# A change to a kernel

A Trainium2 kernel in raw Bass. Each change is traced through the code before it is run; then its result is given, and at the end why.

## The inputs

From the reference program:

~~~python
kernel_name = 'mk_gnn_ffn_d1_gnn_r64_27c195'
_drawn_inputs = setup_inputs
def setup_inputs(seed: int=0):
    np.random.seed(seed)
    _w = jnp.asarray
    def _rec_inputs():
        import jax
        import jax.numpy as jnp
        _gk = jax.random.key(seed)
        x = -0.0003713 + 1 * jax.random.normal(jax.random.fold_in(_gk, 1), (50000, 256), jnp.float32)
        src = jax.random.randint(jax.random.fold_in(_gk, 2), (25000,), 0, 50000, jnp.int32)
        dst = jax.random.randint(jax.random.fold_in(_gk, 3), (25000,), 0, 50000, jnp.int32)
        _o = jnp.argsort(dst, stable=True)
        src = src[_o]
        dst = dst[_o]
        edge_weight = 0.00107675 + 0.999702 * jax.random.normal(jax.random.fold_in(_gk, 12), (25000,), jnp.float32)
        return (x, src, dst, edge_weight)
    x, src, dst, edge_weight = _rec_inputs()
    def _L0_gnn_setup():
        import jax, jax.numpy as jnp
        import numpy as np
        N = 50000
        NNZ = 12500
        D = 256
        key = jax.random.key(seed)
        k1, k2, k3, k4 = jax.random.split(key, 4)
        m = jax.random.normal(k1, (N, D), dtype=jnp.float32)
        row = jnp.sort(jax.random.randint(k2, (NNZ,), 0, N))
        col = jax.random.randint(k3, (NNZ,), 0, N)
        vals = jax.random.normal(k4, (NNZ,), dtype=jnp.float32)
        return {'m': m, 'row': row, 'col': col, 'vals': vals}
    _L0_gnn_all = _L0_gnn_setup()
    _L0_gnn_in = {k: v for k, v in _L0_gnn_all.items() if k in ()}
    del _L0_gnn_all
    def _L0_ffn_setup():
        import math
        import jax, jax.numpy as jnp
        import numpy as np
        CAPACITY_FACTOR = 1.25
        key = jax.random.key(seed)
        ks = jax.random.split(key, 5)
        B, L, D, F, E = (8, 128, 256, 1024, 8)
        h = jax.random.normal(ks[0], (B, L, D), dtype=jnp.float32)
        gate_w = jax.random.normal(ks[1], (D, E), dtype=jnp.float32) * 0.02
        gate_b = jnp.zeros((E,), dtype=jnp.float32)
        w1 = jax.random.normal(ks[2], (E, D, F), dtype=jnp.float32) * (1.0 / math.sqrt(D))
        b1 = jnp.zeros((E, F), dtype=jnp.float32)
        w2 = jax.random.normal(ks[3], (E, F, D), dtype=jnp.float32) * (1.0 / math.sqrt(F))
        b2 = jnp.zeros((E, D), dtype=jnp.float32)
        return {'h': h, 'gate_w': gate_w, 'gate_b': gate_b, 'w1': w1, 'b1': b1, 'w2': w2, 'b2': b2}
    _L0_ffn_all = _L0_ffn_setup()
    _L0_ffn_in = {k: v for k, v in _L0_ffn_all.items() if k in ('gate_w', 'gate_b', 'w1', 'b1', 'w2', 'b2')}
    del _L0_ffn_all
    return {'x': x, 'src': src, 'dst': dst, 'edge_weight': edge_weight, 'L0_ffn_gate_w': _L0_ffn_in['gate_w'], 'L0_ffn_gate_b': _L0_ffn_in['gate_b'], 'L0_ffn_w1': _L0_ffn_in['w1'], 'L0_ffn_b1': _L0_ffn_in['b1'], 'L0_ffn_w2': _L0_ffn_in['w2'], 'L0_ffn_b2': _L0_ffn_in['b2']}
def setup_inputs(seed=0):
    import zlib
    import numpy as np
    out = dict(_drawn_inputs(seed))
    spreads = {'L0_ffn_gate_b': (0.0, 0.1), 'L0_ffn_b1': (0.0, 0.742), 'L0_ffn_b2': (0.0, 0.524)}
    factors = {}
    for name, (base, spread) in spreads.items():
        noise = np.random.default_rng([zlib.crc32(name.encode()), seed]).standard_normal(out[name].shape)
        drawn = base * np.exp(spread * noise) if base else spread * noise
        out[name] = jnp.asarray(drawn.astype(out[name].dtype))
    for name, factor in factors.items():
        out[name] = (out[name] * factor).astype(out[name].dtype)
    return out
~~~

## The kernel

This version passes the check below. Parts that the changes do not touch are left out, as marked.

~~~python
import math
from contextlib import ExitStack
import concourse.bass as bass
from concourse import mybir
ALU = mybir.AluOpType
ACT = mybir.ActivationFunctionType
AX = mybir.AxisListType
F32 = mybir.dt.float32
F32R = mybir.dt.float32r
F16 = mybir.dt.float16
I32 = mybir.dt.int32
U8 = mybir.dt.uint8
P = 128
G = 8
STEP = G * P
EPS = 1e-5
# ... lines 17 to 23 stand in the diff
    def inc(self):
        self.n += 1
        return 1
    def now(self):
        return self.base + self.n
HOLD = 6
INPUTS = 3
def steps(eng, total, unroll, body):
    for r in range(unroll):
        body(0, r)
    with eng.Fori(1, total // unroll) as i:
        for r in range(unroll):
            body(i, r)
    for r in range(total % unroll):
        body(total // unroll, r)
def edge_and_constants(nc, ctx, t):
    x, src, dst, weight = t["x"], t["src"], t["dst"], t["weight"]
    agg = t["agg"]
    N, D = x.shape
    M = src.shape[0]
    S = -(-M // STEP)
    LAST = S - 1
    REPEATED = S * STEP - M
    assert REPEATED < STEP and LAST % HOLD == 0
    def base_of(i, r):
        return M - STEP if (isinstance(i, int) and HOLD * i + r == LAST) else i * (HOLD * STEP) + r * STEP
    def sb(name, shape, dt):
        return ctx.enter_context(nc.sbuf_tensor(name, shape, dt))
    def sem(name):
        return ctx.enter_context(nc.semaphore(name))
    zeros = sb("zeros16", [P, 16 * D], F16)
    src_row = sb("src_row", [P, INPUTS, STEP], I32)
# ... lines 56 to 63 left out
    earlier = sb("earlier", [P, 2, G, P], F16)
    stats = sb("e_stats", [P, G, 6], F32)
    mv = sb("e_mv", [P, 2, G, 2], F32)
    std = sb("e_std", [P, 2, G], F32)
    rstd = sb("e_rstd", [P, 2, G], F32)
    offset = sb("e_offset", [P, 2, G], F32)
# ... lines 70 to 74 left out
    shift = sb("shift", [P, G], F32)
    target = sb("target", [P, HOLD, G], I32)
    ones, before, ident, eps = t["ones"], t["before"], t["ident"], t["eps"]
    ps_sum = ctx.enter_context(nc.psum_tensor("ps_sum", [P, G, D], F32))
    ps_cnt = ctx.enter_context(nc.psum_tensor("ps_cnt", [P, 512], F32))
    weights_loaded = sem("weights_loaded")
    set_up = sem("set_up")
    pool_set = sem("pool_set")
# ... lines 83 to 87 left out
    stats_ready = sem("e_stats_ready")
    std_ready = sem("e_std_ready")
# ... lines 90 to 96 left out
    step = sem("e_step")
    BANKS = G * D // 512
    PER_BANK = G // BANKS
    AHEAD = HOLD - 1
    turn = lambda i, r: (HOLD // INPUTS) * i + r // INPUTS
# ... lines 102 to 105 left out
    with nc.Block() as block:
        @block.sync
        def _(sp):
            def load(i, r):
                s, h = HOLD * i + r, r % INPUTS
                if not (isinstance(i, int) and s < INPUTS):
                    sp.wait_ge(edge_done, s + 1 - INPUTS)
                b = base_of(i, r)
                sp.dma_start(dst_col[:, h, :], row_view(dst[bass.ds(b, STEP)])).then_inc(idx_loaded[h], 16)
                sp.dma_start(src_col[:, h, :], row_view(src[bass.ds(b, STEP)])).then_inc(idx_loaded[h], 16)
                sp.dma_start(w_col[:, h, :], row_view(weight[bass.ds(b, STEP)])).then_inc(idx_loaded[h], 16)
                sp.dma_start(src_row[:, h, :], src[bass.ds(b, STEP)].partition_broadcast(P))\
                    .then_inc(idx_loaded[h], 16)
            steps(sp, S, HOLD, load)
            w1, w2, raw = t["w1"], t["w2"], t["raw"]
            WF = raw.shape[1] // 2
# ... lines 122 to 195 left out
            def body(i, r):
                s, h, q = HOLD * i + r, r % 2, r % INPUTS
                zero(i)
                act.wait_ge(stats_ready, s + 1)
                act.activation(std[:, h, :], mv[:, h, :, 1], ACT.Sqrt, bias=eps[:, 0:1]).then_inc(std_ready, 1)
                zero(i)
                act.wait_ge(scale_ready, s + 1)
                if not (isinstance(i, int) and s < 2):
                    act.wait_ge(msg_ready, s - 1)
                for c in range(G):
                    last = act.activation(norm16[:, h, c, :], rows[:, q, c, :], ACT.Identity,
                                          bias=offset[:, h, c:c + 1], scale=rstd[:, h, c:c + 1])
                last.then_inc(norm_done, 1)
                if not (isinstance(i, int) and i == 0):
                    act.wait_ge(added[r], 16 * G * i)
                for b in range(BANKS):
                    zero(i)
                    act.wait_ge(summed, BANKS * s + b + 1)
                    part = slice(b * PER_BANK, (b + 1) * PER_BANK)
                    act.activation(sums[:, r, part, :], ps_sum[:, part, :], ACT.Copy).then_inc(sums_out, 1)
# ... lines 216 to 218 left out
        def _(v):
# ... lines 220 to 225 left out
            SET, PER = 1, 6
# ... lines 227 to 231 left out
            def body(i, r):
# ... lines 233 to 237 left out
                v.wait_ge(gathered[q], 16 * G * (turn(i, r) + 1))
                for c in range(G):
                    last = v.bn_stats(stats[:, c, :], rows[:, q, c, :])
                last.then_inc(step, n.inc())
                v.wait_ge(step, n.now())
                v.nop(nofuse=True)
                for c in range(G):
                    last = v.bn_aggr(mv[:, h, c, :], stats[:, c, :])
                last.then_inc(stats_ready, 1)
                v.tensor_copy(w32[:, h, :], w16[:, h, :])
                v.tensor_tensor(shift[:], spare[:], srcf[:, h, :], ALU.subtract).then_inc(step, n.inc())
                if isinstance(i, int) and s == LAST and REPEATED:
                    assert REPEATED % G == 0
                    v.wait_ge(step, n.now())
                    v.memset(w32[0:REPEATED // G, h, :], 0.0).then_inc(step, 1)
                    n.base += 1
                if not (isinstance(i, int) and s < 2):
                    v.wait_ge(summed, BANKS * (s - 1))
                masks(h, q, range(G // 2))
                v.wait_ge(std_ready, s + 1)
                v.reciprocal(rstd[:, h, :], std[:, h, :]).then_inc(step, n.inc())
                masks(h, q, range(G // 2, G // 2 + 1))
                v.wait_ge(step, n.now())
                v.scalar_tensor_tensor(out=offset[:, h, :], in0=mv[:, h, :, 0], scalar=-1.0, in1=rstd[:, h, :],
                                       op0=ALU.mult, op1=ALU.mult).then_inc(scale_ready, 1)
                masks(h, q, range(G // 2 + 1, G)).then_inc(step, n.inc())
                v.wait_ge(step, n.now())
                for c in range(G):
                    last = v.tensor_tensor(earlier[:, h, c, :],
                                           same[:, h, c, :].rearrange("j (p a) -> j a p", a=G)[:, c, :],
                                           before[:], ALU.mult)
                last.then_inc(masks_ready, 1)
                v.wait_ge(norm_done, s + 1)
                for c in range(G):
                    last = v.tensor_scalar(msg[:, h, c, :], norm16[:, h, c, :], w32[:, h, c:c + 1], None, ALU.mult)
                last.then_inc(msg_ready, 1)
                v.wait_ge(counted, s + 1)
                v.scalar_tensor_tensor(out=shift[:], in0=ps_cnt[:, 0:G], scalar=0.5, in1=shift[:],
                                       op0=ALU.is_gt, op1=ALU.mult).then_inc(step, n.inc())
                v.wait_ge(step, n.now())
                if not (isinstance(i, int) and i == 0):
                    v.wait_ge(added[r], 16 * G * i)
                v.tensor_tensor(target[:, r, :], shift[:], srcf[:, h, :], ALU.add).then_inc(edge_done, 1)
                assert n.n == PER, n.n
            steps(v, S, HOLD, body)
        @block.tensor
        def _(pe):
            def body(i, r):
# ... lines 286 to 288 left out
                if not (isinstance(i, int) and s == 0):
                    pe.wait_ge(edge_done, s)
                for c in range(G):
                    for b in range(c):
                        pe.matmul(ps_cnt[:, c:c + 1], seen(b, c), ones[:, 0:1], start=(b == 0), stop=False)
                    last = pe.matmul(ps_cnt[:, c:c + 1], earlier[:, h, c, :], ones[:, 0:1],
                                     start=(c == 0), stop=True)
                last.then_inc(counted, 1)
                pe.wait_ge(msg_ready, s + 1)
                for k in range(BANKS):
                    if not (isinstance(i, int) and s == 0):
                        pe.wait_ge(sums_out, BANKS * (s - 1) + k + 1)
                    for c in range(k * PER_BANK, (k + 1) * PER_BANK):
                        for b in range(G):
                            last = pe.matmul(ps_sum[:, c, :], seen(b, c), msg[:, h, b, :],
                                             start=(b == 0), stop=(b == G - 1))
                    last.then_inc(summed, 1)
            steps(pe, S, HOLD, body)
def route_tokens(nc, ctx, t):
    x, agg, slots, out = t["x"], t["agg"], t["slots"], t["out"]
    gate_w, gate_b = t["gate_w"], t["gate_b"]
    N, D = x.shape
# ... lines 311 to 386 stand in the diff
    gated = sem("gated")
    hot_ready = sem("hot_ready")
    ranked = sem("ranked")
    slot_ready = sem("slot_ready")
# ... lines 391 to 399 stand in the diff
            sp.dma_start(gw[:], gate_w.rearrange("(k p) e -> p k e", p=P)).then_inc(consts, 16)
# ... lines 401 to 441 stand in the diff
            pool.affine_select(out=fresh[:], in_=fresh[:], compare_op=ALU.is_ge, fill=0.0, base=-REPEATED,
# ... lines 443 to 450 stand in the diff
                        out=slots[:, :], out_offset=bass.IndirectOffsetOnAxis(ap=slot_i[:, r, g:g + 1], axis=0),
                        in_=rec[:, r, g, :], in_offset=None, bounds_check=E * QUEUE - 1, oob_is_err=False,
                    ).then_inc(sent[r], 16)
            steps(pool, S, RING, body)
            for r in range(RING):
# ... lines 456 to 668 stand in the diff
            v.scalar_tensor_tensor(out=halves[:], in0=halves[:], scalar=2.0, in1=count[:],
                                   op0=ALU.add, op1=ALU.subtract).then_inc(step, n.inc())
# ... lines 671 to 689 stand in the diff
            v.tensor_copy(half_unit[:], wholes[:])
# ... lines 691 to 698 stand in the diff
    first_unit, first_row, first_blank = t["first_unit"], t["first_row"], t["first_blank"]
    half_unit, half_row = t["half_unit"], t["half_row"]
    E, D, F = w1.shape
    N = out.shape[0]
    W = slots.shape[1]
    QUEUE, UNIT, UMAX = t["QUEUE"], t["UNIT"], t["UMAX"]
    KD, KF = D // P, F // P
    SUB = UNIT // P
    WF = KD * F
    assert KF * D == WF and E >= 6 and E % 2 == 0
    BLANK = UNIT + UNIT // 2
    HUGE = 1e4
    LEAD, KEEP = 2, 4
    def sb(name, shape, dt):
        return ctx.enter_context(nc.sbuf_tensor(name, shape, dt))
    def sem(name):
        return ctx.enter_context(nc.semaphore(name))
    raw, whi, wlo = t["raw"], t["whi"], t["wlo"]
    b1r = sb("b1r", [E * KF, P], F32)
    b1c = sb("b1c", [P, E * KF], F32)
    b1e = sb("b1e", [P, KF], F32)
    b2b = sb("b2b", [P, E, D], F32)
    b2e = sb("b2e", [P, D], F32)
    rec = sb("u_rec", [P, SUB, W], F32)
    own = sb("own_rec", [P, 2, SUB, W], F32)
    x1 = sb("u_x1", [P, SUB, D], F32)
    keep = sb("keep", [P, KEEP, SUB, D], F32)
    blank = sb("blank", [P, BLANK // P, W], F32)
    token = sb("u_token", [P, SUB], I32)
    hn = sb("hn", [P, SUB, D], F32)
    xhi = sb("xhi", [P, KD, UNIT], F32R)
# ... lines 730 to 740 left out
    ident = t["ident"]
    ps_T = ctx.enter_context(nc.psum_tensor("u_T", [P, KD, UNIT], F32))
    ps_H = ctx.enter_context(nc.psum_tensor("u_H", [P, 2, UNIT], F32))
    ps_Y = ctx.enter_context(nc.psum_tensor("u_Y", [P, SUB, 512], F32))
# ... lines 745 to 754 left out
    split = sem("split")
# ... lines 756 to 762 left out
    turned = sem("u_turned")
# ... lines 764 to 772 left out
    kept = sem("u_kept")
    step = sem("u_step")
# ... lines 775 to 795 left out
    with nc.Block() as block:
# ... lines 797 to 805 left out
            def load(u, row):
                sp.dma_start(rec[:], slots[bass.ds(row, UNIT), :].rearrange("(s p) w -> p s w", p=P))\
                    .then_inc(rec_loaded, 16)
# ... lines 809 to 850 left out
            pool.sem_inc(split, SEED["split"])
# ... lines 852 to 894 left out
            act.sem_inc(kept, SEED["kept"])
# ... lines 896 to 929 left out
        def _(v):
# ... lines 931 to 938 left out
            PER = 6
            def normalise(u):
                v.wait_ge(gathered, 16 * SUB * (u + 1))
                v.tensor_copy(own[:, u % 2], rec[:])
                if not isinstance(u, int):
                    v.wait_ge(turned, u)
                for s in range(SUB):
                    last = v.tensor_scalar(hn[:, s, :], x1[:, s, :], rec[:, s, MEAN:MEAN + 1],
                                           rec[:, s, RSTD:RSTD + 1], ALU.subtract, ALU.mult)
                last.then_inc(hn_ready, 1)
# ... lines 949 to 1036 left out
def build_program(nc, x, src, dst, edge_weight, gate_w, gate_b, w1, b1, w2, b2, out):
    N, D = x.shape
    E = gate_w.shape[1]
    C = max(1, math.ceil(CAPACITY_FACTOR * N / E))
    UNIT = 4 * P
    UMAX = -(-C // UNIT)
    QUEUE = (UMAX + 1) * UNIT
    W = LOGIT + E
    AGG = -(-(N + STEP) // (16 * P)) * (16 * P)
    t = dict(x=x, src=src, dst=dst, weight=edge_weight, gate_w=gate_w, gate_b=gate_b, w1=w1, b1=b1,
             w2=w2, b2=b2, out=out, C=C, QUEUE=QUEUE, UNIT=UNIT, UMAX=UMAX)
    t["agg"] = nc.dram_tensor("agg", (AGG, D), F16, kind="Internal").ap()
    t["slots"] = nc.dram_tensor("slots", (E * QUEUE, W), F32, kind="Internal").ap()
    with ExitStack() as outer:
        t["ident"] = outer.enter_context(nc.sbuf_tensor("ident", [P, P], F32))
        t["before"] = outer.enter_context(nc.sbuf_tensor("before", [P, P], F16))
        t["ones"] = outer.enter_context(nc.sbuf_tensor("ones", [P, P], F16))
        t["eps"] = outer.enter_context(nc.sbuf_tensor("eps", [P, 1], F32))
# ... lines 1055 to 1058 left out
        t["raw"] = outer.enter_context(nc.sbuf_tensor("raw", [P, 2 * WF], F32))
        with ExitStack() as ctx:
            edge_and_constants(nc, ctx, t)
        t["whi"] = outer.enter_context(nc.sbuf_tensor("whi", [P, 2, 2 * WF], F32R))
        t["wlo"] = outer.enter_context(nc.sbuf_tensor("wlo", [P, 2, 2 * WF], F32R))
# ... lines 1064 to 1083 left out
~~~

## The check

Each version is built for the chip and then run in the instruction-level simulator with its race detector on. The run must end, and the outputs must be finite and agree with the reference within bounds. A version can fail by a data race, a semaphore race, a deadlock, NaN or inf, wrong values, a read of memory that it has not written, or a refusal by the build. The simulator fills memory that was never written with NaN and refuses most reads of bytes that still belong to an earlier tile.

## Change 1, to the kernel above

~~~diff
--- before.py
+++ after.py
@@ -17,7 +17,8 @@
 CAPACITY_FACTOR = 1.25
 FLAG = float(1 << 20)
 MEAN, RSTD, TOKEN, LOGIT = 0, 1, 2, 3
-RING = 4
+RING = 8
+AGGS = 4
 class Count:
     def __init__(self, base):
         self.base, self.n = base, 0
@@ -311,76 +312,82 @@
     E = gate_w.shape[1]
     KD = D // P
     W = slots.shape[1]
-    C, QUEUE = t["C"], t["QUEUE"]
+    C, QUEUE, UNIT, UMAX = t["C"], t["QUEUE"], t["UNIT"], t["UMAX"]
     S = -(-N // STEP)
     LAST = S - 1
     REPEATED = S * STEP - N
-    assert LAST % RING == 0
+    assert LAST % RING == 0 and RING % AGGS == 0 and S // RING >= 2
     def base_of(i, r):
         s = RING * i + r
         return N - STEP if (isinstance(i, int) and s == LAST) else i * (RING * STEP) + r * STEP
+    def before_of(i, r, back):
+        return (i, r - back) if r >= back else (i - 1, r - back + RING)
     def sb(name, shape, dt):
         return ctx.enter_context(nc.sbuf_tensor(name, shape, dt))
     def sem(name):
         return ctx.enter_context(nc.semaphore(name))
-    xt = sb("xt", [P, 2, G, D], F32)
-    at = sb("at", [P, 2, G, D], F16)
     x1 = sb("x1", [P, RING, G, D], F32)
+    at = sb("at", [P, AGGS, G, D], F16)
     rec = sb("rec", [P, RING, G, W], F32)
     h = sb("h", [P, 2, G, D], F32)
     hT = sb("hT", [P, G * KD, P], F32)
     gw = sb("gw", [P, KD, E], F32)
     gb = sb("gb", [P, E], F32)
+    ident16 = sb("ident16", [P, P], F16)
     stats = sb("t_stats", [P, G, 6], F32)
-    mv = sb("t_mv", [P, 2, G, 2], F32)
     std = sb("t_std", [P, 2, G], F32)
     shift = sb("t_shift", [P, 2, G], F32)
     token_i = sb("token_i", [P, G], I32)
-    token = sb("token", [P, G], F32)
+    token = sb("token", [P, 2, G], F32)
+    stride = sb("stride", [P, 1], F32)
+    repeat = sb("repeat", [P, 1], F32)
     expert_i = sb("expert_i", [P, E], I32)
     expert = sb("expert", [P, E], F32)
     prefer = sb("prefer", [P, E], F32)
-    limit = sb("limit", [P, E], F32)
     fresh = sb("fresh", [P, G], F16)
+    stale = sb("stale", [P, G], F32)
     upto = sb("upto", [P, P], F16)
-    lg = sb("lg", [P, G, E], F32)
     cand = sb("cand", [P, G, E], F32)
     top = sb("top", [P, G], F32)
-    best = sb("best", [P, G], F32)
+    best = sb("best", [P, 2, G], F32)
     hot = sb("hot", [P, 2, G, E], F16)
     place = sb("place", [P, 2, G + 1, E], F32)
-    kept_hot = sb("kept_hot", [P, G, E], F32)
     own = sb("own", [P, G, E], F32)
-    kept = sb("kept", [P, G], F32)
     where = sb("where", [P, G], F32)
+    full = sb("full", [P, G], F32)
     slot_i = sb("slot_i", [P, RING, G], I32)
     ones, before, ident, eps = t["ones"], t["before"], t["ident"], t["eps"]
-    ps_T = ctx.enter_context(nc.psum_tensor("ps_T", [P, G * KD, P], F32))
+    ps_A = ctx.enter_context(nc.psum_tensor("ps_A", [P, G, D], F32))
+    ps_T = ctx.enter_context(nc.psum_tensor("ps_T", [P, 2, 4, P], F32))
     ps_L = ctx.enter_context(nc.psum_tensor("ps_L", [P, 512], F32))
     ps_R = ctx.enter_context(nc.psum_tensor("ps_R", [P, 512], F32))
-    logits = ps_L[:, 0:G * E].rearrange("p (g e) -> p g e", g=G)
-    ranks = ps_R[:, 0:(G + 1) * E].rearrange("p (g e) -> p g e", g=G + 1)
-    bound_i = sb("bound_i", [1, E, t["UMAX"]], I32)
+    logits = ps_L[:, 0:2 * G * E].rearrange("p (b g e) -> p b g e", b=2, g=G)
+    ranks = ps_R[:, 0:2 * (G + 1) * E].rearrange("p (b g e) -> p b g e", b=2, g=G + 1)
+    bound_i = sb("bound_i", [1, E, UMAX], I32)
     filled = sb("filled", [1, E], F32)
     queued = sb("queued", [1, E], F32)
-    over = sb("over", [1, E, t["UMAX"]], F32)
+    over = sb("over", [1, E, UMAX], F32)
+    beyond = sb("beyond", [1, E, UMAX], F32)
     count = sb("count", [1, E], F32)
+    wholes = sb("wholes", [1, E], F32)
+    halves = sb("halves", [1, E], F32)
     begin = sb("begin", [1, E + 1], F32)
     offset = sb("offset", [1, E], F32)
-    beyond = sb("beyond", [1, E, t["UMAX"]], F32)
-    wholes = sb("wholes", [1, E], F32)
-    halves = sb("halves", [1, E], F32)
     half_at = sb("half_at", [1, E], F32)
     first_unit, first_row, first_blank = t["first_unit"], t["first_row"], t["first_blank"]
     half_unit, half_row = t["half_unit"], t["half_row"]
     consts = sem("t_consts")
     split = sem("t_split")
     pool_set = sem("t_pool_set")
-    loaded = [sem(f"t_loaded{r}") for r in range(2)]
+    vector_set = sem("t_vector_set")
+    x_loaded = [sem(f"x_loaded{r}") for r in range(RING)]
+    agg_loaded = [sem(f"agg_loaded{r}") for r in range(AGGS)]
+    agg_up = sem("agg_up")
     x1_ready = sem("x1_ready")
     stats_ready = sem("t_stats_ready")
     std_ready = sem("t_std_ready")
     norm_ready = sem("norm_ready")
+    token_next = sem("token_next")
     h_ready = sem("h_ready")
     turned = sem("turned")
     hT_ready = sem("hT_ready")
@@ -391,9 +398,12 @@
     out_written = [sem(f"out_written{r}") for r in range(RING)]
     sent = [sem(f"sent{r}") for r in range(RING)]
     step = sem("t_step")
-    step_b = sem("t_step_b")
+    scaled = sem("t_scaled")
+    chosen = sem("t_chosen")
+    placed = sem("t_placed")
     BANKS = G * KD * P // 512
     PER_BANK = G * KD // BANKS
+    LEAD = 3
     with nc.Block() as block:
         @block.sync
         def _(sp):
@@ -401,41 +411,37 @@
             sp.dma_start(gb[:], gate_b.partition_broadcast(P)).then_inc(consts, 16)
             def load(i, r):
                 s = RING * i + r
-                if not (isinstance(i, int) and s < 2):
-                    sp.wait_ge(x1_ready, s - 1)
                 b = base_of(i, r)
-                sp.dma_start(xt[:, r % 2], x[bass.ds(b, STEP), :].rearrange("(p g) d -> p g d", g=G))\
-                    .then_inc(loaded[r % 2], 16)
-                sp.dma_start(at[:, r % 2], agg[bass.ds(b, STEP), :].rearrange("(p g) d -> p g d", g=G))\
-                    .then_inc(loaded[r % 2], 16)
-            def store(i, r, b):
+                if not (isinstance(i, int) and s < AGGS):
+                    sp.wait_ge(agg_up, s + 1 - AGGS)
+                sp.dma_start(at[:, r % AGGS], agg[bass.ds(b, STEP), :].rearrange("(p g) d -> p g d", g=G))\
+                    .then_inc(agg_loaded[r % AGGS], 16)
+                if not (isinstance(i, int) and i == 0):
+                    sp.wait_ge(out_written[r], 16 * i)
+                    sp.wait_ge(h_ready, BANKS * (s + 1 - RING))
+                sp.dma_start(x1[:, r], x[bass.ds(b, STEP), :].rearrange("(p g) d -> p g d", g=G))\
+                    .then_inc(x_loaded[r], 16)
+            def store(i, r):
                 sp.wait_ge(x1_ready, RING * i + r + 1)
-                sp.dma_start(out[bass.ds(b, STEP), :].rearrange("(p g) d -> p g d", g=G), x1[:, r])\
+                sp.dma_start(out[bass.ds(base_of(i, r), STEP), :].rearrange("(p g) d -> p g d", g=G), x1[:, r])\
                     .then_inc(out_written[r], 16)
-            load(0, 0)
-            for r in range(1, RING):
-                load(0, r)
-                store(0, r - 1, base_of(0, r - 1))
-            with sp.Fori(1, S // RING) as i:
-                for r in range(RING):
-                    load(i, r)
-                    if r:
-                        store(i, r - 1, base_of(i, r - 1))
-                    else:
-                        store(i - 1, RING - 1, base_of(i - 1, RING - 1))
+            def body(i, r):
+                if not (isinstance(i, int) and RING * i + r < LEAD):
+                    store(*before_of(i, r, LEAD))
+                load(i, r)
+            steps(sp, S, RING, body)
             n = S // RING
-            load(n, 0)
-            store(n - 1, RING - 1, base_of(n - 1, RING - 1))
+            for back in range(LEAD - 1, 0, -1):
+                store(*before_of(n, 0, back))
             sp.wait_ge(out_written[RING - 1], 16 * n)
-            store(n, 0, base_of(n, 0))
+            store(n, 0)
             for r in range(RING):
                 sp.wait_ge(out_written[r], 16 * (n + (r == 0)))
         @block.gpsimd
         def _(pool):
             pool.iota(token_i[:], [[1, G]], base=0, channel_multiplier=G).then_inc(pool_set, 1)
             pool.iota(expert_i[:], [[1, E]], base=0, channel_multiplier=0).then_inc(pool_set, 1)
-            pool.iota(bound_i[:], [[0, E], [t["UNIT"], t["UMAX"]]], base=0, channel_multiplier=0)\
-                .then_inc(pool_set, 1)
+            pool.iota(bound_i[:], [[0, E], [UNIT, UMAX]], base=0, channel_multiplier=0).then_inc(pool_set, 1)
             pool.memset(fresh[:], 1.0).then_inc(pool_set, 1)
             pool.memset(upto[:], 1.0).then_inc(pool_set, 1)
             pool.wait_ge(pool_set, 5)
@@ -443,8 +449,14 @@
                                pattern=[[1, G]], channel_multiplier=G).then_inc(pool_set, 1)
             pool.affine_select(out=upto[:], in_=upto[:], compare_op=ALU.is_ge, fill=0.0, base=0,
                                pattern=[[1, P]], channel_multiplier=-1).then_inc(pool_set, 1)
+            raw, whi, wlo = t["raw"], t["whi"], t["wlo"]
+            pool.tensor_copy(whi[:, 0, :], raw[:]).then_inc(split, 1)
+            pool.wait_ge(split, 1)
+            pool.tensor_tensor(wlo[:, 0, :], raw[:], whi[:, 0, :].bitcast(F32), ALU.subtract).then_inc(split, 1)
             def body(i, r):
-                pool.wait_ge(slot_ready, RING * i + r + 1)
+                s = RING * i + r
+                pool.wait_ge(slot_ready, s + 1)
+                pool.wait_ge(token_next, s + 1)
                 pool.nop(nofuse=True)
                 for g in range(G):
                     pool.indirect_dma_start(
@@ -456,213 +468,250 @@
                 pool.wait_ge(sent[r], 16 * G * (S // RING + (r < S % RING)))
         @block.scalar
         def _(act):
+            act.wait_ge(vector_set, 1)
+            def deviation(i, r):
+                s = RING * i + r
+                act.wait_ge(stats_ready, s + 1)
+                act.activation(std[:, r % 2, :], rec[:, r, :, RSTD], ACT.Sqrt, bias=eps[:, 0:1])\
+                    .then_inc(std_ready, 1)
+            def number(i, r):
+                s = RING * i + r
+                q = r % 2
+                last_step = isinstance(i, int) and s == LAST
+                if not (isinstance(i, int) and i == 0):
+                    act.wait_ge(sent[r], 16 * G * i)
+                if not (isinstance(i, int) and s == 0):
+                    act.wait_ge(token_next, s)
+                act.activation(rec[:, r, :, TOKEN].bitcast(I32), token[:, q, :], ACT.Identity,
+                               bias=repeat[:, 0:1] if last_step else 0.0)
+                act.activation(token[:, 1 - q, :], token[:, q, :], ACT.Identity, bias=stride[:, 0:1])\
+                    .then_inc(token_next, 1)
             def body(i, r):
                 s = RING * i + r
                 q = r % 2
-                act.wait_ge(stats_ready, s + 1)
-                act.activation(std[:, q, :], mv[:, q, :, 1], ACT.Sqrt, bias=eps[:, 0:1]).then_inc(std_ready, 1)
+                number(i, r)
                 act.wait_ge(norm_ready, s + 1)
                 if not (isinstance(i, int) and s < 2):
                     act.wait_ge(turned, BANKS * (s - 1))
                 act.nop(nofuse=True)
+                def normalise(k):
+                    for g in range(k * G // BANKS, (k + 1) * G // BANKS):
+                        last = act.activation(h[:, q, g, :], x1[:, r, g, :], ACT.Identity,
+                                              bias=shift[:, q, g:g + 1], scale=rec[:, r, g, RSTD:RSTD + 1])
+                    last.then_inc(h_ready, 1)
                 def copy(k):
                     if k == 0 and not (isinstance(i, int) and s < 1):
                         act.wait_ge(gated, s)
                     act.wait_ge(turned, BANKS * s + k + 1)
                     part = slice(k * PER_BANK, (k + 1) * PER_BANK)
-                    act.activation(hT[:, part, :], ps_T[:, part, :], ACT.Copy).then_inc(hT_ready, 1)
-                for k in range(BANKS):
-                    for g in range(k * G // BANKS, (k + 1) * G // BANKS):
-                        last = act.activation(h[:, q, g, :], x1[:, r, g, :], ACT.Identity,
-                                              bias=shift[:, q, g:g + 1], scale=rec[:, r, g, RSTD:RSTD + 1])
-                    last.then_inc(h_ready, 1)
-                    if k:
-                        copy(k - 1)
-                copy(BANKS - 1)
+                    act.activation(hT[:, part, :], ps_T[:, k % 2], ACT.Copy).then_inc(hT_ready, 1)
+                normalise(0)
+                normalise(1)
+                copy(0)
+                normalise(2)
+                copy(1)
+                if not (isinstance(i, int) and s == LAST):
+                    deviation(*((i, r + 1) if r + 1 < RING else (i + 1, 0)))
+                normalise(3)
+                copy(2)
+                copy(3)
+            deviation(0, 0)
             steps(act, S, RING, body)
         @block.tensor
         def _(pe):
+            def aggregate(i, r):
+                s = RING * i + r
+                pe.wait_ge(agg_loaded[r % AGGS], 16 * ((RING // AGGS) * i + r // AGGS + 1))
+                if not (isinstance(i, int) and s == 0):
+                    pe.wait_ge(x1_ready, s)
+                for g in range(G):
+                    last = pe.matmul(ps_A[:, g, :], ident16[:], at[:, r % AGGS, g, :], start=True, stop=True)
+                last.then_inc(agg_up, 1)
             def rank(i, r):
                 s = RING * i + r
                 q = r % 2
                 pe.wait_ge(hot_ready, s + 1)
-                if not (isinstance(i, int) and s < 1):
-                    pe.wait_ge(slot_ready, s)
+                if not (isinstance(i, int) and s < 2):
+                    pe.wait_ge(slot_ready, s - 1)
                 for g in range(G):
-                    pe.matmul(ranks[:, 0:g + 1, :], before[:], hot[:, q, g, :].unsqueeze(1).broadcast_to([P, g + 1, E]),
+                    pe.matmul(ranks[:, q, 0:g + 1, :], before[:],
+                              hot[:, q, g, :].unsqueeze(1).broadcast_to([P, g + 1, E]),
                               start=(g == 0), stop=False, skip_group_check=True)
                 for g in range(G - 1):
-                    pe.matmul(ranks[:, g + 1:G, :], upto[:],
+                    pe.matmul(ranks[:, q, g + 1:G, :], upto[:],
                               hot[:, q, g, :].unsqueeze(1).broadcast_to([P, G - 1 - g, E]),
                               start=False, stop=False, skip_group_check=True)
                 for g in range(G):
-                    last = pe.matmul(ranks[:, G, :], ones[:], hot[:, q, g, :],
+                    last = pe.matmul(ranks[:, q, G, :], ones[:], hot[:, q, g, :],
                                      start=False, stop=(g == G - 1), skip_group_check=True)
                 last.then_inc(ranked, 1)
-            def gate(s, k, i):
+            def gate(i, r, k):
+                s = RING * i + r
+                q = r % 2
                 pe.wait_ge(hT_ready, BANKS * s + k + 1)
-                if not (isinstance(i, int) and isinstance(s, int) and s < 1):
-                    pe.wait_ge(hot_ready, s)
-                else:
-                    pe.wait_ge(consts, 32)
+                if k == 0:
+                    if not (isinstance(i, int) and s < 2):
+                        pe.wait_ge(hot_ready, s - 1)
+                    pe.matmul(logits[:, q], ident[:], gb[:].unsqueeze(1).broadcast_to([P, G, E]),
+                              start=True, stop=False, skip_group_check=True)
                 for g in range(k * G // BANKS, (k + 1) * G // BANKS):
                     for kd in range(KD):
-                        last = pe.matmul(logits[:, g, :], hT[:, g * KD + kd, :], gw[:, kd, :],
-                                         start=(kd == 0), stop=(kd == KD - 1))
+                        last = pe.matmul(logits[:, q, g, :], hT[:, g * KD + kd, :], gw[:, kd, :],
+                                         start=False, stop=(kd == KD - 1), skip_group_check=True)
                 if k == BANKS - 1:
                     last.then_inc(gated, 1)
+            def turn(i, r, k):
+                s = RING * i + r
+                q = r % 2
+                pe.wait_ge(h_ready, BANKS * s + k + 1)
+                if not (isinstance(i, int) and s < 1 and k < 2):
+                    pe.wait_ge(hT_ready, BANKS * s + k - 1)
+                for n in range(PER_BANK):
+                    g, kd = divmod(k * PER_BANK + n, KD)
+                    last = pe.transpose(ps_T[:, k % 2, n, :], h[:, q, g, kd * P:(kd + 1) * P], ident[:])
+                last.then_inc(turned, 1)
             def body(i, r):
                 s = RING * i + r
-                q = r % 2
-                for k in range(BANKS):
-                    pe.wait_ge(h_ready, BANKS * s + k + 1)
-                    if not (isinstance(i, int) and s < 1):
-                        pe.wait_ge(hT_ready, BANKS * (s - 1) + k + 1)
-                    for n in range(k * PER_BANK, (k + 1) * PER_BANK):
-                        g, kd = divmod(n, KD)
-                        last = pe.transpose(ps_T[:, n, :], h[:, q, g, kd * P:(kd + 1) * P], ident[:])
-                    last.then_inc(turned, 1)
-                    if k == 1 and not (isinstance(i, int) and s < 1):
-                        rank(*((i, r - 1) if r else (i - 1, RING - 1)))
-                    if k:
-                        gate(s, k - 1, i)
-                gate(s, BANKS - 1, i)
+                if not (isinstance(i, int) and s == LAST):
+                    aggregate(*((i, r + 1) if r + 1 < RING else (i + 1, 0)))
+                turn(i, r, 0)
+                turn(i, r, 1)
+                gate(i, r, 0)
+                turn(i, r, 2)
+                gate(i, r, 1)
+                turn(i, r, 3)
+                gate(i, r, 2)
+                if not (isinstance(i, int) and s == 0):
+                    rank(*before_of(i, r, 1))
+                gate(i, r, 3)
+            pe.wait_ge(vector_set, 1)
+            pe.wait_ge(consts, 32)
+            aggregate(0, 0)
             steps(pe, S, RING, body)
-            rank(LAST // RING, 0)
+            rank(S // RING, 0)
         @block.vector
         def _(v):
+            v.tensor_copy(ident16[:], ident[:])
+            v.memset(stride[:], float(STEP))
+            v.memset(repeat[:], -float(REPEATED))
+            v.memset(place[:, 1, G, :], 0.0)
             v.wait_ge(pool_set, 7)
-            v.tensor_copy(token[:], token_i[:])
+            v.tensor_scalar(stale[:], fresh[:], -FLAG, FLAG, ALU.mult, ALU.add)
             v.tensor_copy(expert[:], expert_i[:]).then_inc(step, 1)
             v.wait_ge(step, 1)
-            v.tensor_scalar(prefer[:], expert[:], -1.0, float(E), ALU.mult, ALU.add)
-            v.tensor_scalar(limit[:], expert[:], float(QUEUE), float(C), ALU.mult, ALU.add)
-            v.tensor_scalar(place[:, 1, G, :], expert[:], float(QUEUE), None, ALU.mult).then_inc(step, 1)
+            v.tensor_scalar(prefer[:], expert[:], -1.0, float(E), ALU.mult, ALU.add).then_inc(step, 1)
             v.wait_ge(step, 2)
-            v.wait_ge(consts, 32)
-            SET, PER_A, PER_B, CHOICE = 2, 4, 12, 6
-            def steps_before(i, r, back):
-                return (i, r - back) if r >= back else (i - 1, r - back + RING)
-            def statistics(i, r, n):
-                s = RING * i + r
-                q = r % 2
-                last_step = isinstance(i, int) and s == LAST
-                v.wait_ge(loaded[q], 32 * ((RING // 2) * i + r // 2 + 1))
-                if not (isinstance(i, int) and i == 0):
-                    v.wait_ge(sent[r], 16 * G * i)
-                    v.wait_ge(out_written[r], 16 * i)
-                v.tensor_tensor(x1[:, r], xt[:, q], at[:, q], ALU.add).then_inc(x1_ready, 1)
-                if not (isinstance(i, int) and s < 2):
-                    slot(*steps_before(i, r, 2), Count((s - 2) * PER_B + CHOICE))
+            v.tensor_copy(token[:, 0, :], token_i[:]).then_inc(vector_set, 1)
+            SET = 2
+            def add(i, r):
+                s = RING * i + r
+                v.wait_ge(agg_up, s + 1)
+                v.wait_ge(x_loaded[r], 16 * (i + 1))
+                v.tensor_tensor(x1[:, r], ps_A[:], x1[:, r], ALU.add).then_inc(x1_ready, 1)
+            def statistics(i, r):
+                s = RING * i + r
                 v.wait_ge(x1_ready, s + 1)
                 for g in range(G):
                     last = v.bn_stats(stats[:, g, :], x1[:, r, g, :])
-                last.then_inc(step, n.inc())
-                if last_step:
-                    v.tensor_scalar(token[:], token[:], -float(REPEATED), None, ALU.add).then_inc(step, n.inc())
-                else:
-                    v.engine_nop().then_inc(step, n.inc())
-                v.wait_ge(step, n.now())
+                last.then_inc(step, 1)
+                if not (isinstance(i, int) and i == 0):
+                    v.wait_ge(sent[r], 16 * G * i)
+                v.wait_ge(step, s + (1 + SET))
                 v.nop(nofuse=True)
                 for g in range(G):
-                    last = v.bn_aggr(mv[:, q, g, :], stats[:, g, :])
+                    last = v.bn_aggr(rec[:, r, g, MEAN:RSTD + 1], stats[:, g, :])
                 last.then_inc(stats_ready, 1)
-            def scales(i, r, n):
+            def scales(i, r):
                 s = RING * i + r
                 q = r % 2
-                v.tensor_copy(rec[:, r, :, TOKEN].bitcast(I32), token[:]).then_inc(step, n.inc())
-                v.wait_ge(step, n.now())
-                v.tensor_scalar(token[:], token[:], float(STEP), None, ALU.add)
-                v.tensor_copy(rec[:, r, :, MEAN], mv[:, q, :, 0])
                 v.wait_ge(std_ready, s + 1)
-                v.reciprocal(rec[:, r, :, RSTD], std[:, q, :]).then_inc(step, n.inc())
-                v.wait_ge(step, n.now())
-                v.scalar_tensor_tensor(out=shift[:, q, :], in0=mv[:, q, :, 0], scalar=-1.0,
-                                       in1=rec[:, r, :, RSTD], op0=ALU.mult, op1=ALU.mult)\
-                    .then_inc(norm_ready, 1)
-                assert n.n == PER_A, n.n
-            def choice(i, r, n):
+                v.reciprocal(rec[:, r, :, RSTD], std[:, q, :]).then_inc(scaled, 1)
+                v.wait_ge(scaled, s + 1)
+                if not (isinstance(i, int) and s < 2):
+                    v.wait_ge(h_ready, BANKS * (s - 1))
+                v.scalar_tensor_tensor(out=shift[:, q, :], in0=rec[:, r, :, MEAN], scalar=-1.0,
+                                       in1=rec[:, r, :, RSTD], op0=ALU.mult, op1=ALU.mult).then_inc(norm_ready, 1)
+            def choice(i, r):
                 s = RING * i + r
                 q = r % 2
+                n = Count(s * 4)
                 last_step = isinstance(i, int) and s == LAST
                 v.wait_ge(gated, s + 1)
-                v.tensor_tensor(lg[:], logits, gb[:].unsqueeze(1).broadcast_to([P, G, E]), ALU.add)\
-                    .then_inc(step_b, n.inc())
-                v.wait_ge(step_b, n.now())
-                v.tensor_reduce(top[:], lg[:], AX.X, ALU.max).then_inc(step_b, n.inc())
-                v.wait_ge(step_b, n.now())
+                v.tensor_reduce(top[:], logits[:, q], AX.X, ALU.max).then_inc(chosen, n.inc())
+                v.wait_ge(chosen, n.now())
                 less = rec[:, r, :, LOGIT:LOGIT + E]
-                v.tensor_tensor(less, lg[:], top[:].unsqueeze(2).broadcast_to([P, G, E]), ALU.subtract)\
-                    .then_inc(step_b, n.inc())
-                v.wait_ge(step_b, n.now())
+                v.tensor_tensor(less, logits[:, q], top[:].unsqueeze(2).broadcast_to([P, G, E]), ALU.subtract)\
+                    .then_inc(chosen, n.inc())
+                v.wait_ge(chosen, n.now())
                 v.scalar_tensor_tensor(out=cand[:], in0=less, scalar=0.0,
                                        in1=prefer[:].unsqueeze(1).broadcast_to([P, G, E]),
-                                       op0=ALU.is_equal, op1=ALU.mult).then_inc(step_b, n.inc())
-                v.wait_ge(step_b, n.now())
-                v.tensor_reduce(best[:], cand[:], AX.X, ALU.max).then_inc(step_b, n.inc())
-                v.wait_ge(step_b, n.now())
+                                       op0=ALU.is_equal, op1=ALU.mult).then_inc(chosen, n.inc())
+                v.wait_ge(chosen, n.now())
+                v.tensor_reduce(best[:, q, :], cand[:], AX.X, ALU.max).then_inc(chosen, n.inc())
+                v.wait_ge(chosen, n.now())
+                assert n.n == 4
+                first = own[:] if last_step else hot[:, q]
+                pick = v.tensor_tensor(first, cand[:], best[:, q, :].unsqueeze(2).broadcast_to([P, G, E]), ALU.is_equal)
                 if last_step:
-                    v.tensor_tensor(own[:], cand[:], best[:].unsqueeze(2).broadcast_to([P, G, E]), ALU.is_equal)\
-                        .then_inc(step_b, n.inc())
-                    v.wait_ge(step_b, n.now())
-                    v.tensor_tensor(hot[:, q], own[:], fresh[:].unsqueeze(2).broadcast_to([P, G, E]), ALU.mult)\
-                        .then_inc(hot_ready, 1)
-                else:
-                    v.tensor_tensor(hot[:, q], cand[:], best[:].unsqueeze(2).broadcast_to([P, G, E]), ALU.is_equal)\
-                        .then_inc(hot_ready, 1)
-                    v.engine_nop().then_inc(step_b, n.inc())
-            def slot(i, r, n):
+                    pick.then_inc(chosen, 1)
+                    v.wait_ge(chosen, n.now() + 1)
+                    pick = v.tensor_tensor(hot[:, q], own[:], fresh[:].unsqueeze(2).broadcast_to([P, G, E]), ALU.mult)
+                pick.then_inc(hot_ready, 1)
+            def slot(i, r):
                 s = RING * i + r
                 q = r % 2
+                n = Count(s * 4)
+                last_step = isinstance(i, int) and s == LAST
                 v.wait_ge(ranked, s + 1)
                 v.wait_ge(hot_ready, s + 1)
-                v.tensor_tensor(place[:, q], ranks, place[:, 1 - q, G, :].unsqueeze(1).broadcast_to([P, G + 1, E]),
-                                ALU.add).then_inc(step_b, n.inc())
-                v.wait_ge(step_b, n.now())
-                v.tensor_tensor(kept_hot[:], place[:, q, 0:G, :], limit[:].unsqueeze(1).broadcast_to([P, G, E]),
-                                ALU.is_lt)
-                v.tensor_tensor(own[:], place[:, q, 0:G, :], hot[:, q], ALU.mult).then_inc(step_b, n.inc())
-                v.wait_ge(step_b, n.now())
-                v.tensor_tensor(kept_hot[:], kept_hot[:], hot[:, q], ALU.mult).then_inc(step_b, n.inc())
-                v.tensor_reduce(where[:], own[:], AX.X, ALU.add).then_inc(step_b, n.inc())
-                v.wait_ge(step_b, n.now())
-                v.tensor_reduce(kept[:], kept_hot[:], AX.X, ALU.add).then_inc(step_b, n.inc())
-                v.wait_ge(step_b, n.now())
-                v.scalar_tensor_tensor(out=where[:], in0=kept[:], scalar=-FLAG, in1=where[:],
-                                       op0=ALU.mult, op1=ALU.add).then_inc(step_b, n.inc())
-                v.wait_ge(step_b, n.now())
-                v.tensor_scalar(slot_i[:, r, :], where[:], FLAG, None, ALU.add).then_inc(slot_ready, 1)
-                assert n.n == PER_B - CHOICE, n.n
+                v.tensor_tensor(place[:, q], ranks[:, q],
+                                place[:, 1 - q, G, :].unsqueeze(1).broadcast_to([P, G + 1, E]),
+                                ALU.add).then_inc(placed, n.inc())
+                v.wait_ge(placed, n.now())
+                v.tensor_tensor(own[:], place[:, q, 0:G, :], hot[:, q], ALU.mult).then_inc(placed, n.inc())
+                v.wait_ge(placed, n.now())
+                v.tensor_reduce(where[:], own[:], AX.X, ALU.add).then_inc(placed, n.inc())
+                v.wait_ge(placed, n.now())
+                v.tensor_scalar(full[:], where[:], float(C), FLAG, ALU.is_ge, ALU.mult)
+                v.scalar_tensor_tensor(out=where[:], in0=best[:, q, :], scalar=-float(QUEUE), in1=where[:],
+                                       op0=ALU.mult, op1=ALU.add).then_inc(placed, n.inc())
+                v.wait_ge(placed, n.now())
+                assert n.n == 4
+                if last_step:
+                    v.tensor_tensor(full[:], full[:], stale[:], ALU.add).then_inc(placed, 1)
+                    v.wait_ge(placed, n.now() + 1)
+                v.scalar_tensor_tensor(out=slot_i[:, r, :], in0=where[:], scalar=float(E * QUEUE), in1=full[:],
+                                       op0=ALU.add, op1=ALU.add).then_inc(slot_ready, 1)
             def body(i, r):
                 s = RING * i + r
-                a = Count(s * PER_A + SET)
-                statistics(i, r, a)
-                scales(i, r, a)
+                add(i, r)
+                statistics(i, r)
+                if not (isinstance(i, int) and s < 2):
+                    slot(*before_of(i, r, 2))
+                scales(i, r)
                 if not (isinstance(i, int) and s == 0):
-                    choice(*steps_before(i, r, 1), Count((s - 1) * PER_B))
+                    choice(*before_of(i, r, 1))
             steps(v, S, RING, body)
-            n = LAST // RING
-            slot(*steps_before(n, 0, 1), Count((LAST - 1) * PER_B + CHOICE))
-            choice(n, 0, Count(LAST * PER_B))
-            slot(n, 0, Count(LAST * PER_B + CHOICE))
-            raw, whi, wlo = t["raw"], t["whi"], t["wlo"]
-            v.tensor_copy(whi[:, 0, :], raw[:]).then_inc(split, 1)
-            n = Count(S * PER_A + SET)
+            n = S // RING
+            slot(*before_of(n, 0, 1))
+            choice(n, 0)
+            slot(n, 0)
+            n = Count(S + SET)
             v.wait_ge(slot_ready, S)
-            v.tensor_tensor(filled[:], place[0:1, LAST % 2, G, :], limit[0:1, :], ALU.min).then_inc(step, n.inc())
+            v.tensor_scalar(queued[:], place[0:1, LAST % 2, G, :], float(C), None, ALU.min).then_inc(step, n.inc())
             v.wait_ge(step, n.now())
-            v.scalar_tensor_tensor(out=queued[:], in0=expert[0:1, :], scalar=-float(QUEUE), in1=filled[:],
-                                   op0=ALU.mult, op1=ALU.add).then_inc(step, n.inc())
-            v.wait_ge(step, n.now())
-            v.tensor_tensor(over[:], queued[:].unsqueeze(2).broadcast_to([1, E, t["UMAX"]]), bound_i[:], ALU.is_gt)\
+            v.scalar_tensor_tensor(out=filled[:], in0=expert[0:1, :], scalar=float(QUEUE), in1=queued[:],
+                                   op0=ALU.mult, op1=ALU.add)
+            v.tensor_tensor(over[:], queued[:].unsqueeze(2).broadcast_to([1, E, UMAX]), bound_i[:], ALU.is_gt)\
                 .then_inc(step, n.inc())
             v.wait_ge(step, n.now())
             v.tensor_reduce(count[:], over[:], AX.X, ALU.add).then_inc(step, n.inc())
-            v.tensor_scalar(queued[:], queued[:], -float(t["UNIT"] // 2), None, ALU.add).then_inc(step, n.inc())
+            v.tensor_scalar(queued[:], queued[:], -float(UNIT // 2), None, ALU.add).then_inc(step, n.inc())
             v.wait_ge(step, n.now())
-            v.tensor_tensor(beyond[:], queued[:].unsqueeze(2).broadcast_to([1, E, t["UMAX"]]), bound_i[:], ALU.is_gt)\
+            v.tensor_tensor(beyond[:], queued[:].unsqueeze(2).broadcast_to([1, E, UMAX]), bound_i[:], ALU.is_gt)\
                 .then_inc(step, n.inc())
             v.tensor_scalar(wholes[:], count[:], -1.0, 1.0, ALU.add, ALU.max).then_inc(step, n.inc())
+            v.memset(begin[:], 0.0)
             v.wait_ge(step, n.now())
             v.tensor_reduce(halves[:], beyond[:], AX.X, ALU.add).then_inc(step, n.inc())
             v.wait_ge(step, n.now())
@@ -671,19 +720,18 @@
             v.wait_ge(step, n.now())
             v.scalar_tensor_tensor(out=count[:], in0=halves[:], scalar=1.0, in1=wholes[:],
                                    op0=ALU.max, op1=ALU.add).then_inc(step, n.inc())
-            v.memset(begin[:], 0.0).then_inc(step, n.inc())
             v.wait_ge(step, n.now())
             for e in range(E):
-                v.scalar_tensor_tensor(out=begin[:, e + 1:e + 2], in0=count[:, e:e + 1], scalar=1.0,
-                                       in1=begin[:, e:e + 1], op0=ALU.max, op1=ALU.add).then_inc(step, n.inc())
+                v.tensor_tensor(begin[:, e + 1:e + 2], count[:, e:e + 1], begin[:, e:e + 1], ALU.add)\
+                    .then_inc(step, n.inc())
                 v.wait_ge(step, n.now())
             v.tensor_tensor(wholes[:], wholes[:], begin[:, 0:E], ALU.add).then_inc(step, n.inc())
             v.tensor_scalar(offset[:], expert[0:1, :], float(QUEUE), None, ALU.mult).then_inc(step, n.inc())
             v.wait_ge(step, n.now())
-            v.scalar_tensor_tensor(out=offset[:], in0=begin[:, 0:E], scalar=-float(t["UNIT"]), in1=offset[:],
+            v.scalar_tensor_tensor(out=offset[:], in0=begin[:, 0:E], scalar=-float(UNIT), in1=offset[:],
                                    op0=ALU.mult, op1=ALU.add).then_inc(step, n.inc())
             v.wait_ge(step, n.now())
-            v.scalar_tensor_tensor(out=half_at[:], in0=wholes[:], scalar=float(t["UNIT"] // 2), in1=offset[:],
+            v.scalar_tensor_tensor(out=half_at[:], in0=wholes[:], scalar=float(UNIT // 2), in1=offset[:],
                                    op0=ALU.mult, op1=ALU.add).then_inc(step, n.inc())
             v.wait_ge(step, n.now())
             v.tensor_copy(first_unit[:], begin[:])
@@ -691,8 +739,6 @@
             v.tensor_copy(half_row[:], half_at[:])
             v.tensor_copy(first_row[:], offset[:])
             v.tensor_copy(first_blank[:], filled[:]).then_inc(step, n.inc())
-            v.wait_ge(split, 1)
-            v.tensor_tensor(wlo[:, 0, :], raw[:], whi[:, 0, :].bitcast(F32), ALU.subtract)
 def run_experts(nc, ctx, t):
     slots, out = t["slots"], t["out"]
     w1, b1, w2, b2 = t["w1"], t["b1"], t["w2"], t["b2"]
~~~

### Trace

1. The hunks, in the diff's order.
   - Constants: `RING` goes from 4 to 8, and `AGGS = 4` is new.
   - Buffers: `xt`, `mv`, `lg`, `limit` and `kept*` go. `x1` gets 8 slots, `at` 4, `token` and `best` 2. `ident16`, `stride`, `repeat`, `stale` and `full` are new. PSUM holds `ps_A`, a two-bank `ps_T`, `ps_L` and `ps_R`, the last two split in halves by `q`.
   - Semaphores: `x_loaded`, `agg_loaded`, `agg_up`, `vector_set`, `token_next`, `scaled`, `chosen` and `placed` replace `loaded` and `step_b`.
   - sync: x is loaded straight into `x1`, and stores trail by `LEAD = 3`.
   - gpsimd: takes over the `whi`/`wlo` split and waits on `token_next`.
   - scalar: `deviation` and `number` are new.
   - tensor: `aggregate`, a bias matmul in `gate`, and looser waits.
   - vector: shorter `choice` and `slot`, new counts, and a rearranged tail.

2. Sizes. N=50000 gives S=49, LAST=48, REPEATED=176, and E=8. 48%8=0, 8%4=0 and 49//8=6, so the assert holds. C=7813, UMAX=16, QUEUE=8704.
   - PSUM: `ps_A` is 8 KiB (4 banks), `ps_T` 4 KiB (2), and `ps_L` and `ps_R` 1 each, 8 in all.
   - SBUF: x1 64, at 16, h 16, hT 8, rec 2.75, raw 16, whi 32 and wlo 32 make 186.75 KiB. The small tiles add about 6. About 208 is usable by the Trainium skill's SBUF page, so it fits.

3. sync. Is a slot of `at` overwritten early? Load s waits `agg_up >= s-3`, so aggregate(s-4), the last reader of that slot, is done. For `x1[:, r]`, load s waits `out_written[r] >= 16*i` and `h_ready >= 4*(s-7)`, so the store and normalise of s-8 are done. bn_stats of s-8 precedes norm_ready and so h_ready. One DMA is in flight per semaphore, so `16*(i+1)` and `16*(2*i + r//4 + 1)` are exact.
   Tail: body(6,0) stores 45 and loads 48, then 46 and 47 are stored. `out_written[7] >= 96` orders the overlapping rows of store 47 before store 48. Closed.

4. gpsimd. `whi` and `wlo` stand outside the edge stage's context, and the wait on `split` separates copy from subtract. `pool_set` still ends at 7. In the body, `slot_ready >= s+1` covers MEAN, RSTD and LOGIT, which Vector writes, and `token_next >= s+1` covers TOKEN, written just before the signalling activation on the FIFO Scalar queue. No column of the 11 is left unwritten.

5. `number`. Token s%2 is read and the other is written with +1024, after `token_next >= s`. Token 0 comes from Vector before `vector_set`, which Scalar awaits. Step 48 holds 49152+8p+g and adds -176, giving base 48976 = N-STEP. TOKEN overwrites a slot only after `sent[r] >= 128*i`. Closed.

6. `aggregate` and `add`. `ident16` is written before `vector_set`, and PE waits for that. Each matmul fills half a bank, and nothing accumulates, so the second start in a bank clears bits without losing data. aggregate(s+1) waits `x1_ready >= s+1`, so `ps_A` has been read. The add has one PSUM input, which is legal. Closed.

7. `ps_T`. turn(s,k) waits `hT_ready >= 4s+k-1`: for k=2 that is copy(0), and for k=0 it is copy(2) of s-1, the last user of bank 0. copy(0) waits `gated >= s`, so hT is free. Closed.

8. Deadlock? Scalar's body s waits in the middle for `stats_ready >= s+2`. Vector reaches statistics(s+1) after choice(s-1), which needs gate(s-1,3), and after add(s+1), which needs aggregate(s+1). PE issues that at the head of body s on `x1_ready >= s+1`. slot(s-1), which needs rank(s-1) and so copy(2) of s, stands after statistics(s+1). There is no cycle. At s=48 deviation and aggregate are skipped, and rank(6,0) follows choice(48).

9. Vector counts. Set-up leaves `step` at 2, and bn_stats of step s makes s+3, matching `s + (1 + SET)`. `chosen` and `placed` add 4 per step, and 5 at the last. The tail starts at 51 = 49+2, and every `n.inc()` has its instruction; the memset of `begin` lost both. bn_aggr writes var into RSTD, Scalar reads it, and reciprocal overwrites it after `std_ready`. `shift` waits for h_ready of s-2.

10. Slot arithmetic. best = E-e, so where - best*QUEUE + E*QUEUE = e*QUEUE + rank. Rank >= C adds FLAG = 1048576, above the bound 69631. In step 48 a stale row has hot=0, so rank 0, and `stale` adds FLAG. `filled` is e*QUEUE + min(count, C), as before. count >= 1 already, so the dropped max changes nothing.

11. Bias matmul. `start=True` covers all 64 columns of logits[:, q] and the later matmuls accumulate. The start clears bits of the other half, whose group closed with gate(s-1,3). Its data stay. `consts >= 32` covers gb and gw.

12. `ps_R`. Does rank(s) meet slot(s-1) on one bank? rank(s) waits `hot_ready >= s+1`, set by choice(s), which Vector runs after slot(s-1). Ordered, even across halves.

13. `ps_L`. gate(s,0) now waits only `hot_ready >= s-1`, that is choice(s-2). choice(s-1) reads the other half after scales(s). The bytes are disjoint, but both halves share one bank, and no semaphore puts choice(s-1) before gate(s,0). The Trainium skill's PSUM page says same-bank, same-quadrant access at one moment is a collision even on disjoint columns.
   Can they meet in time? choice(s-1) starts right after norm_ready(s), or as soon as gate(s-1,3) ends, and its two reads cover 64 elements each. gate(s,0) needs normalise(0) and normalise(1), i.e. four 256-wide activations, two turns and copy(0), all after norm_ready(s); its turns also stand after gate(s-1,3) on PE. The reads finish well before under ordinary timing. It is a possible fault, real only for a bank-grained ordering check.

14. Weighing. Bytes, counts, values and liveness all close. The one open point is the `ps_L` bank shared by halves, where the bytes are kept apart by `q` and by `pe.wait_ge(hot_ready, s - 1)`, and the time gap is wide. The riskiest new access otherwise is the x load into `x1[:, r]`, closed by `sp.wait_ge(h_ready, BANKS * (s + 1 - RING))`. The forecast is a pass, with a data race on `ps_L` as the main alternative.

Verdict before the run: it passes the check (chance of passing: 61 in 100).

### Result

The version failed with a data race.

~~~text
PsumBankConflict: PSUM bank conflict (core 0): PE WRITE(ps_L) and the earlier DVE READ(ps_L) both use PSUM bank 6, partitions 0-31, and nothing orders them: the earlier instruction is DVE instruction #1253 and engine PE is only synchronized with DVE instructions through #1251.
Prior Instruction I-6979 : DVE TensorTensor wait:S[t_chosen]>=1 out=[dt.float32@rec_set+3:[[704, 128], [11, 8], [1, 8]]] in=[dt.float32@ps_L_set:[[512, 128], [1, 64]], dt.float32@top_set:[[8, 128], [1, 8], [0, 8]]] op=AluOpType.subtract  update:S[t_chosen]++1
Current Instruction I-5477 :  PE Matmult wait:S[hT_ready]>=5 out=[dt.float32@ps_L_set+64:[[512, 128], [1, 64]]] in=[dt.float32@gb_set:[[8, 128], [0, 8], [1, 8]], dt.float32@ident_set:[[128, 128], [1, 128]]] start_tensor_calc=True stop_tensor_calc=False tile_size=(128, 128) tile_position=(0, 0) 
~~~

## Trying a fix

Step 13 found this fault. PE's bias matmul of gate(1,0), wait:S[hT_ready]>=5, meets choice(0)'s subtract, DVE #1253, in bank 6; PE is synchronized only through #1251. A repair must order choice(s-1) before gate(s,0). Step 12's order already covers ps_R.

~~~diff
--- before.py
+++ after.py
@@ -551,6 +551,6 @@
                 pe.wait_ge(hT_ready, BANKS * s + k + 1)
                 if k == 0:
-                    if not (isinstance(i, int) and s < 2):
-                        pe.wait_ge(hot_ready, s - 1)
+                    if not (isinstance(i, int) and s < 1):
+                        pe.wait_ge(hot_ready, s)
                     pe.matmul(logits[:, q], ident[:], gb[:].unsqueeze(1).broadcast_to([P, G, E]),
                               start=True, stop=False, skip_group_check=True)
~~~

hot_ready reaches s when choice(s-1) ends, after both of its ps_L reads, so PE cannot start the next bias matmul beside them. choice(s-1) needs gate(s-1,3), rank(s-2), aggregate(s) and deviation(s), all issued before gate(s,0) can be reached, so no cycle forms. No count or space changes. The remaining risk is a second fault later in the stage or in the expert stage, which the stop at step 1 would have hidden; a pass is more likely. Chance of passing: 82 in 100.

The patched version passed the check.

The run confirms the patch in the simulator with the race detector on; the patched version was not run on a chip. It cures the fault: from step 1 on, the bias matmul follows both reads of the previous choice. `hot_ready` also covers the work after the subtract; a wait on that read's `chosen` count would be tighter, but no run tried it. The overlap of `gate(s, 0)` with `choice(s-1)` is given up, so the halves of `logits` now gain nothing.

## Why change 1 failed

The rule that decides the case is the message's: two engines, one PSUM bank and the same partitions, with nothing ordering the pair. The columns are disjoint, and that does not help. The Trainium skill's PSUM page makes overlapping accesses to one bank and quadrant a hardware error, even at disjoint columns. No run shows whether these two would overlap in time on a chip.

Before the change, `gate` carried `pe.wait_ge(hot_ready, s)` from step 1 on, which kept PE behind the previous step's reads.

The trace in hindsight. Step 13 found the pair and said "no semaphore puts choice(s-1) before gate(s,0)". It then discounted this by elapsed time ("The reads finish well before under ordinary timing") and called it real "only for a bank-grained ordering check". The check runs a race detector that asks for an order, so a gap in time does not clear the pair.

Step 14 erred the same way, leaning on disjoint bytes and "the time gap is wide". Its remark that `q` and `pe.wait_ge(hot_ready, s - 1)` keep the bytes apart is true, but that wait gives no order against `choice(s-1)`, and `if not (isinstance(i, int) and s < 2)` omits it at step 1, where the failure came.

Step 12 holds: `hot_ready >= s+1` comes from `choice(s)`, which Vector issues after `slot(s-1)`. The patched version left `ps_R` as it was and passed.

To carry over. When a change splits one PSUM bank into parts or loosens a wait around it, look for an order between every two accesses by different engines to that bank and the same partitions. The order may come from one semaphore wait or from a chain of waits and queue order, as in step 12. Disjoint columns and a long time gap do not replace it.
